# Gated MLP moved from fp32 matmuls to three-term float32r hi/lo products, with split operands held in the attention stacks and the chunk pipeline rescheduled

A Trainium2 kernel in raw Bass, reviewed for correctness before it was run.

## The reference

~~~python
import numpy as np
import jax
import jax.numpy as jnp
def _softmax(x, axis=-1):
    return jax.nn.softmax(x, axis=axis)
def _gelu(x):
    return jax.nn.gelu(x, approximate=True)
def _silu(x):
    return jax.nn.silu(x)
def _sigmoid(x):
    return jax.nn.sigmoid(x)
def _layernorm(x, axis=-1, eps=1e-05):
    m = jnp.mean(x, axis=axis, keepdims=True)
    v = jnp.var(x, axis=axis, keepdims=True)
    return (x - m) / jnp.sqrt(v + eps)
def _scatter_add(tgt, idx, src, axis=0):
    return tgt.at[idx].add(src)
def _segment_sum(src, seg, n):
    return jax.ops.segment_sum(src, seg, n)
kernel_name = 'mk_prb_d1_jaxref_r4_c1e6ea'
def setup_inputs(seed: int=0):
    np.random.seed(seed)
    _w = jnp.asarray
    def _L0_attn_setup():
        import jax, jax.numpy as jnp
        import numpy as np
        B, N, H = (1, 1024, 512)
        NH, HD = (16, H // 16)
        WINDOW = 1024
        EPS = 1e-06
        THETA = 10000.0
        NEG = -1e+30
        def rmsnorm(x, w):
            var = jnp.mean(jnp.square(x.astype(jnp.float32)), axis=-1, keepdims=True)
            return (x * jax.lax.rsqrt(var + EPS)).astype(w.dtype) * w
        def rotate_half(x):
            x1, x2 = (x[..., :x.shape[-1] // 2], x[..., x.shape[-1] // 2:])
            return jnp.concatenate((-x2, x1), axis=-1)
        key = jax.random.key(seed)
        k1, k2, k3 = jax.random.split(key, 3)
        x = jax.random.normal(k1, (B, N, H), dtype=jnp.float32)
        w_qkv = jax.random.normal(k2, (H, 3 * H), dtype=jnp.float32) * (1.0 / np.sqrt(H))
        w_out = jax.random.normal(k3, (H, H), dtype=jnp.float32) * (1.0 / np.sqrt(H))
        q_gamma = jnp.ones((HD,), dtype=jnp.float32)
        k_gamma = jnp.ones((HD,), dtype=jnp.float32)
        return {'x': x, 'w_qkv': w_qkv, 'w_out': w_out, 'q_gamma': q_gamma, 'k_gamma': k_gamma}
    _L0_attn_in = _L0_attn_setup()
    def _L0_ffn_setup():
        import jax, jax.numpy as jnp
        import numpy as np
        CAPACITY = 0.125
        HEAD_DIM = 128
        N_HEADS = 16
        N_KV_HEADS = 8
        ROPE_THETA = 10000.0
        EPS = 1e-06
        def _rms_norm(x, w):
            return x * jax.lax.rsqrt(jnp.mean(x * x, axis=-1, keepdims=True) + EPS) * w
        def _rotate_half(t):
            h = t.shape[-1] // 2
            return jnp.concatenate([-t[..., h:], t[..., :h]], axis=-1)
        key = jax.random.key(seed)
        ks = jax.random.split(key, 12)
        B, T, D = (4, 1024, 512)
        I = 2048
        s = 0.02
        return {'hidden_states': jax.random.normal(ks[0], (B, T, D), jnp.float32), 'w_router': jax.random.normal(ks[1], (D,), jnp.float32) * s, 'wq': jax.random.normal(ks[2], (D, N_HEADS * HEAD_DIM), jnp.float32) * s, 'bq': jnp.zeros((N_HEADS * HEAD_DIM,), jnp.float32), 'wk': jax.random.normal(ks[3], (D, N_KV_HEADS * HEAD_DIM), jnp.float32) * s, 'bk': jnp.zeros((N_KV_HEADS * HEAD_DIM,), jnp.float32), 'wv': jax.random.normal(ks[4], (D, N_KV_HEADS * HEAD_DIM), jnp.float32) * s, 'bv': jnp.zeros((N_KV_HEADS * HEAD_DIM,), jnp.float32), 'wo': jax.random.normal(ks[5], (N_HEADS * HEAD_DIM, D), jnp.float32) * s, 'w_gate': jax.random.normal(ks[6], (D, I), jnp.float32) * s, 'w_up': jax.random.normal(ks[7], (D, I), jnp.float32) * s, 'w_down': jax.random.normal(ks[8], (I, D), jnp.float32) * s, 'ln1_w': jnp.ones((D,), jnp.float32), 'ln2_w': jnp.ones((D,), jnp.float32)}
    _L0_ffn_in = _L0_ffn_setup()
    _d = {'L0_attn_x': _L0_attn_in['x'], 'L0_attn_w_qkv': _L0_attn_in['w_qkv'], 'L0_attn_w_out': _L0_attn_in['w_out'], 'L0_attn_q_gamma': _L0_attn_in['q_gamma'], 'L0_attn_k_gamma': _L0_attn_in['k_gamma'], 'L0_ffn_w_router': _L0_ffn_in['w_router'], 'L0_ffn_wq': _L0_ffn_in['wq'], 'L0_ffn_bq': _L0_ffn_in['bq'], 'L0_ffn_wk': _L0_ffn_in['wk'], 'L0_ffn_bk': _L0_ffn_in['bk'], 'L0_ffn_wv': _L0_ffn_in['wv'], 'L0_ffn_bv': _L0_ffn_in['bv'], 'L0_ffn_wo': _L0_ffn_in['wo'], 'L0_ffn_w_gate': _L0_ffn_in['w_gate'], 'L0_ffn_w_up': _L0_ffn_in['w_up'], 'L0_ffn_w_down': _L0_ffn_in['w_down'], 'L0_ffn_ln1_w': _L0_ffn_in['ln1_w'], 'L0_ffn_ln2_w': _L0_ffn_in['ln2_w']}
    _x0 = _d['L0_attn_x']
    _d['L0_attn_x'] = jax.random.normal(jax.random.fold_in(jax.random.key(seed), 1), (4, 1024, 512), dtype=_x0.dtype)
    del _x0
    return _d
def reference(L0_attn_x, L0_attn_w_qkv, L0_attn_w_out, L0_attn_q_gamma, L0_attn_k_gamma, L0_ffn_w_router, L0_ffn_wq, L0_ffn_bq, L0_ffn_wk, L0_ffn_bk, L0_ffn_wv, L0_ffn_bv, L0_ffn_wo, L0_ffn_w_gate, L0_ffn_w_up, L0_ffn_w_down, L0_ffn_ln1_w, L0_ffn_ln2_w):
    def _L0_attn_ref(x, w_qkv, w_out, q_gamma, k_gamma):
        import jax, jax.numpy as jnp
        import numpy as np
        B, N, H = (1, 1024, 512)
        NH, HD = (16, H // 16)
        WINDOW = 1024
        EPS = 1e-06
        THETA = 10000.0
        NEG = -1e+30
        def rmsnorm(x, w):
            var = jnp.mean(jnp.square(x.astype(jnp.float32)), axis=-1, keepdims=True)
            return (x * jax.lax.rsqrt(var + EPS)).astype(w.dtype) * w
        def rotate_half(x):
            x1, x2 = (x[..., :x.shape[-1] // 2], x[..., x.shape[-1] // 2:])
            return jnp.concatenate((-x2, x1), axis=-1)
        b, n, _ = x.shape
        qkv = jnp.einsum('bnh,hm->bnm', x, w_qkv)
        q, k, v = jnp.split(qkv, 3, axis=-1)
        q = q.reshape(b, n, NH, HD).transpose(0, 2, 1, 3)
        k = k.reshape(b, n, NH, HD).transpose(0, 2, 1, 3)
        v = v.reshape(b, n, NH, HD).transpose(0, 2, 1, 3)
        q = rmsnorm(q, q_gamma)
        k = rmsnorm(k, k_gamma)
        inv_freq = 1.0 / THETA ** (jnp.arange(0, HD, 2, dtype=jnp.float32) / HD)
        t = jnp.arange(n, dtype=jnp.float32)
        freqs = t[:, None] * inv_freq[None, :]
        emb = jnp.concatenate((freqs, freqs), axis=-1)
        cos = jnp.cos(emb)[None, None, :, :]
        sin = jnp.sin(emb)[None, None, :, :]
        q = q * cos + rotate_half(q) * sin
        k = k * cos + rotate_half(k) * sin
        kv_len = k.shape[-2]
        q_idx = jnp.arange(n)[:, None] + (kv_len - n)
        k_idx = jnp.arange(kv_len)[None, :]
        mask = (q_idx >= k_idx) & (q_idx - k_idx <= WINDOW)
        scores = jnp.einsum('bhqd,bhkd->bhqk', q, k) / np.sqrt(HD)
        scores = jnp.where(mask[None, None, :, :], scores, NEG)
        attn = jax.nn.softmax(scores, axis=-1)
        out = jnp.einsum('bhqk,bhkd->bhqd', attn, v)
        out = out.transpose(0, 2, 1, 3).reshape(b, n, H)
        return jnp.einsum('bnh,hm->bnm', out, w_out)
    def _L0_ffn_ref(hidden_states, w_router, wq, bq, wk, bk, wv, bv, wo, w_gate, w_up, w_down, ln1_w, ln2_w):
        import jax, jax.numpy as jnp
        import numpy as np
        CAPACITY = 0.125
        HEAD_DIM = 128
        N_HEADS = 16
        N_KV_HEADS = 8
        ROPE_THETA = 10000.0
        EPS = 1e-06
        def _rms_norm(x, w):
            return x * jax.lax.rsqrt(jnp.mean(x * x, axis=-1, keepdims=True) + EPS) * w
        def _rotate_half(t):
            h = t.shape[-1] // 2
            return jnp.concatenate([-t[..., h:], t[..., :h]], axis=-1)
        B, T, D = hidden_states.shape
        k = max(1, int(T * CAPACITY))
        scores = jnp.einsum('btd,d->bt', hidden_states, w_router)
        _, idx = jax.lax.top_k(scores, k)
        idx = jnp.sort(idx, axis=-1)
        b = jnp.arange(B)[:, None]
        sel = hidden_states[b, idx]
        sel_scores = scores[b, idx]
        S = B * k
        x = sel.reshape(S, D)
        pos = idx.reshape(S)
        inv_freq = 1.0 / ROPE_THETA ** (jnp.arange(0, HEAD_DIM, 2, dtype=jnp.float32) / HEAD_DIM)
        ang = pos.astype(jnp.float32)[:, None] * inv_freq
        cos = jnp.concatenate([jnp.cos(ang), jnp.cos(ang)], axis=-1)[:, None, :]
        sin = jnp.concatenate([jnp.sin(ang), jnp.sin(ang)], axis=-1)[:, None, :]
        h = _rms_norm(x, ln1_w)
        q = (h @ wq + bq).reshape(S, N_HEADS, HEAD_DIM)
        kk = (h @ wk + bk).reshape(S, N_KV_HEADS, HEAD_DIM)
        v = (h @ wv + bv).reshape(S, N_KV_HEADS, HEAD_DIM)
        q = q * cos + _rotate_half(q) * sin
        kk = kk * cos + _rotate_half(kk) * sin
        rep = N_HEADS // N_KV_HEADS
        kk = jnp.repeat(kk, rep, axis=1)
        v = jnp.repeat(v, rep, axis=1)
        att = jnp.einsum('shd,thd->hst', q, kk) / np.sqrt(HEAD_DIM)
        causal = jnp.tril(jnp.ones((S, S), bool))
        att = jnp.where(causal[None], att, jnp.finfo(att.dtype).min)
        att = jax.nn.softmax(att, axis=-1)
        attn_out = jnp.einsum('hst,thd->shd', att, v).reshape(S, N_HEADS * HEAD_DIM) @ wo
        x1 = x + attn_out
        h2 = _rms_norm(x1, ln2_w)
        mlp = jax.nn.silu(h2 @ w_gate) * (h2 @ w_up) @ w_down
        processed = x1 + mlp
        gate = jax.nn.sigmoid(sel_scores).reshape(S, 1)
        gated = gate * processed + (1.0 - gate) * x
        output = hidden_states.at[b, idx].set(gated.reshape(B, k, D))
        return output
    x = L0_attn_x
    xn = _layernorm(x, axis=-1)
    x = x + _L0_attn_ref(xn, L0_attn_w_qkv, L0_attn_w_out, L0_attn_q_gamma, L0_attn_k_gamma) + _L0_ffn_ref(xn, L0_ffn_w_router, L0_ffn_wq, L0_ffn_bq, L0_ffn_wk, L0_ffn_bk, L0_ffn_wv, L0_ffn_bv, L0_ffn_wo, L0_ffn_w_gate, L0_ffn_w_up, L0_ffn_w_down, L0_ffn_ln1_w, L0_ffn_ln2_w)
    return x
_drawn_inputs = setup_inputs
def setup_inputs(seed=0):
    import zlib
    import numpy as np
    out = dict(_drawn_inputs(seed))
    spreads = {'L0_attn_q_gamma': (1.0, 0.6),
     'L0_attn_k_gamma': (1.0, 0.6),
     'L0_ffn_bq': (0.0, 0.8),
     'L0_ffn_bk': (0.0, 0.8),
     'L0_ffn_bv': (0.0, 0.674),
     'L0_ffn_ln1_w': (1.0, 0.6),
     'L0_ffn_ln2_w': (1.0, 0.6)}
    factors = {'L0_ffn_w_router': 3.109,
     'L0_ffn_wq': 8.0,
     'L0_ffn_wk': 8.0,
     'L0_ffn_wv': 7.216,
     'L0_ffn_wo': 4.197,
     'L0_ffn_w_gate': 4.464,
     'L0_ffn_w_up': 4.371,
     'L0_ffn_w_down': 4.383}
    for name, (base, spread) in spreads.items():
        noise = np.random.default_rng([zlib.crc32(name.encode()), seed]).standard_normal(out[name].shape)
        drawn = base * np.exp(spread * noise) if base else spread * noise
        out[name] = jnp.asarray(drawn.astype(out[name].dtype))
    for name, factor in factors.items():
        out[name] = (out[name] * factor).astype(out[name].dtype)
    return out
~~~

## The kernel before

This version passed the check below.

Parts that the change does not touch are left out, as marked.

~~~python
import concourse.bass as bass
from concourse import mybir
from contextlib import ExitStack
P = 128
B, T, D = 4, 1024, 512
NT = T // P
KD = D // P
AH, AD = 16, 32
HG = P // AD
NG = AH // HG
FH, FKV, FD = 16, 8, 128
REP = FH // FKV
SEL = T // 8
S = B * SEL
ST = S // P
FI = 2048
NC = FI // P
CH = 512
LN_EPS, RMS_EPS = 1e-5, 1e-6
NP = AH // 2
STK = 3 * AD
RH = STK
SLOTS = 4
MASKED = -1e30
C_ID, C_ONE, C_MASK, C_TRI, C_IOTA, C_TIE = 0, 128, 256, 768, 896, 1024
C_W = C_TIE + P
FT_W = 4 * (FD // 2)
def build(nc, x_d, w_qkv_d, w_out_d, qg_d, kg_d, wr_d, wq_d, bq_d, wk_d, bk_d, wv_d, bv_d, wo_d,
          wg_d, wu_d, wd_d, ln1_d, ln2_d, const_d, rope_d, frope_d, out_d):
    f32, f32r, bf16 = mybir.dt.float32, mybir.dt.float32r, mybir.dt.bfloat16
    ALU, ACT, AX = mybir.AluOpType, mybir.ActivationFunctionType, mybir.AxisListType
# ... lines 32 to 43 left out
    with ctx:
        ARENA = 53200 - 8 * T - 4 * NT * STK - P
        arena = ctx.enter_context(nc.sbuf_tensor("arena", [P, ARENA], f32))
        qS = [ctx.enter_context(nc.sbuf_tensor(f"q_stack{i}", [P, 2, T], f32r)) for i in range(2)]
        kS = [ctx.enter_context(nc.sbuf_tensor(f"k_stack{i}", [P, 2, T], f32r)) for i in range(2)]
        stack = ctx.enter_context(nc.sbuf_tensor("stack", [P, 2, NT, 2 * STK], f32r))
        ident_r = ctx.enter_context(nc.sbuf_tensor("ident_r", [P, P], f32r))
        psum = ctx.enter_context(nc.psum_tensor("psum", [P, 8, 512], f32))
        def sem(name):
            return ctx.enter_context(nc.semaphore(name))
# ... lines 54 to 156 left out
        bv_b = early.f(FKV * FD)
        ln1_b = early.f(D)
        ln2_b = early.f(D)
        p2m = Place(mlp_at, mlp_end)
        wg_s = [p2m.f(KD, P) for _ in range(2)]
        wu_s = [p2m.f(KD, P) for _ in range(2)]
        wd_s = [p2m.f(D) for _ in range(2)]
        gain = arena[:, p2m.at:p2m.at + ST * D].rearrange("p (t d) -> p t d", d=D)
        eg = p2m.f(2, S)
        sg = p2m.f(2, S)
        aT = p2m.f(2, S)
        zrow = p2m.f(D)
        p3 = Place(rest, ARENA)
        xn = p3.f(NT, D)
        xnT = p3.f(KD, T)
        probT = xnT.rearrange("p k n -> p (k n)").rearrange("p (s h n) -> p s h n", s=SLOTS, h=2)
        roped = p3.f(NT, 2 * D)
        v = p3.f(NT, D)
        oT = p3.f(NG, T)
        xr = xnT.rearrange("p k n -> p (k n)").rearrange("p (t d) -> p t d", d=D)
        qk = p3.f(2 * D)
        ohT = p3.f(T)
        rot = ohT
        top = p3.f(2, 2 * NT)
        top_rows = p3.f(2, P)
# ... lines 182 to 244 left out
        o2_ready = sem("o2_ready")
        wo_ps = sem("wo_ps")
        x1_ready = sem("x1_ready")
        wm_in0 = sem("wm_in0")
        wm_in1 = sem("wm_in1")
        gu_ps = sem("gu_ps")
        eg_ready = sem("eg_ready")
        sg_1 = sem("sg_1")
        sg_2 = sem("sg_2")
        sg_3 = sem("sg_3")
        aT_ready = sem("aT_ready")
        wm_free = sem("wm_free")
        zero_ready = sem("zero_ready")
        mlp_ps = sem("mlp_ps")
        delta_a = sem("delta_a")
        delta_b = sem("delta_b")
        delta_done = sem("delta_done")
        gate_1 = sem("gate_1")
        gate_2 = sem("gate_2")
        gate_3 = sem("gate_3")
        xb_in = sem("xb_in")
        xn_ready = sem("xn_ready")
        xnT_ps = sem("xnT_ps")
        xnT_ready = sem("xnT_ready")
        qk_ps = sem("qk_ps")
# ... lines 270 to 306 left out
        out_done = [sem(f"out_done{i}") for i in range(SLOTS)]
        def wait(eng, semaphore, value):
            if not isinstance(value, int) or value > 0:
                eng.wait_ge(semaphore, value)
        passed = {e.engine: sem(f"passed_{n}") for n, e in (("sync", nc.sync), ("gpsimd", nc.gpsimd), ("vector", nc.vector))}
        def wait_apart(eng, semaphore, value):
            if isinstance(value, int):
                wait(eng, semaphore, value)
            else:
                eng.wait_ge(semaphore, value)
# ... lines 317 to 319 left out
        def _(sp):
# ... lines 321 to 335 left out
            sp.dma_start(bias_rows[FH:FH + FKV, :], bk_d.rearrange("(h d) -> h d", d=FD)).then_inc(f_const_in, 16)
            sp.dma_start(bv_b, bv_d.partition_broadcast(P)).then_inc(f_const_in, 16)
            sp.dma_start(ln1_b, ln1_d.partition_broadcast(P)).then_inc(f_const_in, 16)
            sp.dma_start(ln2_b, ln2_d.partition_broadcast(P)).then_inc(f_const_in, 16)
            with sp.Fori(1, FKV // 2) as i:
                for u in range(2):
                    sp.wait_ge(wo_ps, i * (2 * ST) + (u - 1) * ST + 1)
                    load_heads(i * 2 + u, u)
            def load_mlp(n, u):
                filled = (wm_in0, wm_in1)[u]
                for dst, src in ((wg_s, wg_v), (wu_s, wu_v)):
                    sp.dma_start(dst[u], src[bass.ds(n, 1), :, :, :].rearrange("n p k c -> p (n k) c")).then_inc(filled, 16)
                sp.dma_start(wd_s[u], wd_v[bass.ds(n, 1), :, :].rearrange("n p c -> p (n c)")).then_inc(filled, 16)
            sp.wait_ge(pT2_ready, FKV * REP * ST)
            sp.wait_ge(o2_ps, FKV * REP + 1)
            for u in range(2):
                load_mlp(u, u)
            sp.dma_start(w_out, wout_v).then_inc(late_in, 16)
            sp.wait_ge(wo_ps, FKV * ST + 1)
            sp.dma_start(w_qkv, wqkv_v).then_inc(late_in, 16)
            with sp.Fori(1, NC // 2) as i:
                for u in range(2):
                    sp.wait_ge(wm_free, i * 2 + u - 1 + 1)
                    load_mlp(i * 2 + u, u)
            sp.wait_ge(gu_ps, 2 * NC)
            sp.wait_ge(hT_ps, 2 * ST)
            sp.dma_start(xn, x_v[0, :, :, :]).then_inc(xb_in, 16)
            def batch(b, first):
                sp.wait_ge(xnT_ps, b * NT + NT)
                nb = (b + 1) % B
                sp.dma_start(xn, x_v[bass.ds(nb, 1), :, :, :].rearrange("b p t d -> p (b t) d")).then_inc(xb_in, 16)
                if not first:
                    sp.wait_ge(v_ps, b * NT + NT)
                    outputs(b - 1, True)
                else:
                    rows(b, 0, 0)
                for p in range(NP):
# ... lines 373 to 375 left out
            def rows(b, p, half):
                sp.wait_ge(toprow_ready, (b * NP + p) * 2 + half + 1)
                sp.dma_start(qS[p % 2][RH:RH + 1, half, :].bitcast(f32), top_rows[0:NT, half, :]).then_inc(row_in[half], 16)
            def outputs(b, more):
                for i in range(SLOTS):
# ... lines 381 to 395 left out
        def _(pool):
# ... lines 397 to 413 left out
            for w in range(2):
                g = gam[:, w, :]
                gb = g.unsqueeze(1).to_broadcast([P, NT, AD])
                scale = AD ** -0.5 if w == 0 else 1.0
                pool.tensor_tensor(cosG[:, :, w, :], rope_raw[:, :, 0:AD], gb, ALU.mult).then_inc(rope_ready, 1)
                for h in range(2):
                    o = h * (AD // 2)
                    gr = g[:, AD // 2 - o:AD - o].unsqueeze(1).to_broadcast([P, NT, AD // 2])
                    last = pool.tensor_tensor(sinG[:, :, w, o:o + AD // 2], rope_raw[:, :, AD + o:AD + o + AD // 2], gr, ALU.mult)
                last.then_inc(rope_ready, 1)
            pool.wait_ge(rope_ready, 4)
            pool.tensor_scalar(cosG[:, :, 0, :], cosG[:, :, 0, :], AD ** -0.5, None, ALU.mult)
            pool.tensor_scalar(sinG[:, :, 0, :], sinG[:, :, 0, :], AD ** -0.5, None, ALU.mult).then_inc(rope_ready, 1)
            for n in range(2):
                pool.wait_ge(ss2_ready, ST * (n + 1))
                pool.tensor_scalar(ms2, ss2, 1.0 / D, RMS_EPS, ALU.mult, ALU.add).then_inc(ms2_ready, 1)
                pool.wait_ge(ms2_ready, n + 1)
                pool.tensor_tensor(rs2, ms2, half_neg[:, 0:ST], ALU.pow).then_inc(rs2_ready, 1)
            pool.wait_ge(delta_done, ST)
            qk4 = qk.rearrange("p (w h d) -> p w h d", w=2, d=AD)
            rot4 = rot.rearrange("p (w h d) -> p w h d", w=2, d=AD)
            def outputs(b):
                mean = ln_mean[:, bass.ds(b, 1), :].rearrange("p b t -> p (b t)")
                rstd = ln_rstd[:, bass.ds(b, 1), :].rearrange("p b t -> p (b t)")
                pool.tensor_tensor(out_shift, mean, rstd, ALU.mult).then_inc(shift_ready, 1)
                pool.tensor_copy(out_scale, rstd).then_inc(scale_ready, 1)
                wait_apart(pool, scale_ready, b * 2 + 1)
                wait_apart(pool, shift_ready, b * 2 + 1)
                pool.tensor_scalar(out_scale, out_scale, 1.0, None, ALU.add).then_inc(scale_ready, 1)
                pool.tensor_scalar(out_shift, out_shift, -1.0, None, ALU.mult).then_inc(shift_ready, 1)
            def build(b, p):
                q = b * NP + p
# ... lines 446 to 458 left out
            def batch(b, first):
                if not first:
                    outputs(b - 1)
                def inverse_rms(t):
# ... lines 463 to 466 left out
                    if t >= 2:
                        wait_apart(pool, scaled, k - 2)
                    pool.tensor_scalar(ms3, ss3, 1.0 / AD, RMS_EPS, ALU.mult, ALU.add).then_inc(ms3_ready, 1)
                    pool.wait_ge(ms3_ready, k)
                    pool.tensor_tensor(rs3[:, t % 2, :], ms3, half_neg, ALU.pow).then_inc(rs3_ready, 1)
                inverse_rms(0)
                for t in range(NT):
# ... lines 474 to 476 left out
                    pool.wait_ge(scaled, k)
                    wait(pool, roped_ready, k - 1)
                    for h in range(2):
                        o = h * (AD // 2)
# ... lines 481 to 500 left out
        def _(act):
            def out_pT(n, m):
                h, t = m // ST, m % ST
                act.wait_ge(pT2_ps, n * 8 + m + 1 + 1)
                act.activation(probT2[h][:, 0:t + 1, t * P:(t + 1) * P],
                               psum[:, 4 + m % 2, 0:(t + 1) * P].rearrange("p (j n) -> p j n", n=P), ACT.Copy).then_inc(pT2_ready, 1)
            for started in (p1_gathered, proj_out):
                act.sem_inc(started, 1)
            def score_row(b):
                act.wait_ge(p1_row_ps, b + 1)
                act.activation(s_row, psum[:, 0:2, :].rearrange("p a n -> p (a n)"), ACT.Copy).then_inc(p1_row, 1)
            def gathered(b, last):
                act.wait_ge(p1_gather_ps, b * 3 + 1)
                act.activation(xsel[:, bass.ds(b, 1), :].rearrange("p b d -> p (b d)"), psum[:, 3, :], ACT.Copy).then_inc(p1_gathered, 1)
                if not last:
                    score_row(b + 1)
                act.wait_ge(p1_gather_ps, b * 3 + 2)
                act.activation(tabsel[:, bass.ds(b, 1), :].rearrange("p b d -> p (b d)"), psum[:, 4, 0:FT_W + 1], ACT.Copy).then_inc(p1_gathered, 1)
                act.wait_ge(p1_gather_ps, b * 3 + 3)
                act.activation(onehotT[:, bass.ds(b, 1), :].rearrange("p b t -> p (b t)"),
                               psum[:, 5:7, :].rearrange("p a n -> p (a n)"), ACT.Copy).then_inc(p1_gathered, 1)
            score_row(0)
            with act.Fori(0, B - 1) as b:
                gathered(b, False)
            gathered(B - 1, True)
            act.wait_ge(p1_gathered, 3 * B + 1)
            act.activation(egate, tabsel[:, :, FT_W], ACT.Exp, scale=-1.0).then_inc(gate_1, 1)
            def turn_h(n):
                for t in range(ST):
                    act.wait_ge(hT_ps, n * ST + t + 1)
                    act.activation(hT[:, :, t * P:(t + 1) * P], psum[:, t, :].rearrange("p (k n) -> p k n", k=KD), ACT.Copy).then_inc(hT_ready, 1)
            turn_h(0)
            act.wait_ge(tabT_ps, 1)
            act.activation(cosT, psum[:, 4, :], ACT.Copy).then_inc(tabT_ready, 1)
            act.activation(sinT, psum[:, 5, :], ACT.Copy).then_inc(tabT_ready, 1)
            act.wait_ge(bias_ps, 1)
            act.activation(biasT, psum[:, 6, 0:FH + FKV], ACT.Copy).then_inc(biasT_ready, 1)
            act.wait_ge(biasT_ready, 1)
            with act.Fori(0, FKV // 2) as i:
                for u in range(2):
                    n = i * 2 + u
                    for r in range(REP + 1):
                        act.wait_ge(proj_ps, n * 4 + r + 1)
# ... lines 544 to 547 left out
                        bcol = biasT[:, bass.ds(n * REP + r, 1)] if r < REP else biasT[:, bass.ds(n + FH, 1)]
                        act.activation(raw[:, r % 2, :], psum[:, r % 2, :], ACT.Identity, bias=bcol).then_inc(proj_out, 1)
                    for m in range(REP * ST):
                        w = (m % ST + 1) * P
                        act.wait_ge(s2_low, n * 8 + m + 1)
                        act.activation(prob2[:, m, 0:w], prob2[:, m, 0:w], ACT.Exp, bias=nmax2[:, m:m + 1], scale=-1.0,
                                       accum_out=den2[:, m:m + 1]).then_inc(s2_exp, 1)
                        if m >= 2:
                            out_pT(n, m - 2)
                    out_pT(n, 6)
                    out_pT(n, 7)
            turn_h(1)
            with act.Fori(0, NC // 2) as i:
                for u in range(2):
                    act.wait_ge(gu_ps, i * 4 + 2 * u + 1)
                    act.wait_ge(sg_3, i * 2 + 1)
                    act.activation(eg[:, u, :], psum[:, 2 * u, :], ACT.Exp, scale=-1.0).then_inc(eg_ready, 1)
            act.wait_ge(delta_done, ST)
            act.activation(ident_r[:, :], ident, ACT.Copy).then_inc(ident_ready, 1)
            sq = psum[:, 6:8, :].rearrange("p a n -> p (a n)")
            def user(b, p, kind, arg):
                q = b * NP + p
                bank = BANK[USERS.index((kind, arg))]
                if kind == "turn":
                    w, h, half = arg
                    n = TURNS.index(arg)
                    if n == 0:
                        wait(act, sc_ps, 2 * (q - 1) * NS)
                        wait(act, m_ps, (q - 1) * len(PIECES))
                    act.wait_ge(stackT_ps, q * 8 + n + 1)
                    dst = kS[p % 2][0:RH, h, half * CH:(half + 1) * CH] if w else qS[p % 2][0:RH, half, h * CH:(h + 1) * CH]
                    act.activation(dst, psum[0:RH, bank, :], ACT.Copy).then_inc(stackT_ready, 1)
                if kind == "top":
                    act.wait_ge(topT_ps, q * 2 + arg + 1)
                    wait(act, row_in[arg], q * 16)
                    act.activation(top_rows[0:NT, arg, :].bitcast(f32r), psum[0:NT, bank, 0:P], ACT.Copy, scale=-1.0).then_inc(toprow_ready, 1)
            def repeat_hi(b, p, w):
                q = b * NP + p
# ... lines 586 to 591 left out
            def copy_v(b, t):
                act.wait_ge(v_ps, b * NT + t + 1)
                act.activation(v[:, t, :], psum[:, 4 + t % 2, :], ACT.Copy).then_inc(v_ready, 1)
            def output(b, t, made):
                if t == 0:
                    act.wait_ge(roped_ready, made * NT)
                    act.activation(ohT, onehotT[:, bass.ds(b, 1), :].rearrange("p b t -> p (b t)"), ACT.Copy).then_inc(oh_ready, 1)
                    act.wait_ge(scale_ready, b * 2 + 2)
                    act.wait_ge(shift_ready, b * 2 + 2)
                act.wait_ge(xr_in[t // 2], b * 16 + 16)
                act.activation(xr[:, t, :], xr[:, t, :], ACT.Identity, bias=out_shift[:, t:t + 1],
                               scale=out_scale[:, t:t + 1]).then_inc(xr_ready, 1)
            def batch(b, first):
                wait(act, o_ps, b * NP * NS)
                for t in range(NT):
                    act.wait_ge(xnT_ps, b * NT + t + 1)
                    act.activation(xnT[:, :, t * P:(t + 1) * P], psum[:, 6 + t % 2, :].rearrange("p (k n) -> p k n", k=KD), ACT.Copy).then_inc(xnT_ready, 1)
                for t in range(NT):
                    a = 2 * (t % 2)
# ... lines 611 to 613 left out
                    if t == 0:
                        act.wait_ge(xnT_ready, b * NT + NT)
                    wait(act, ss3_ready, k - 1)
                    act.activation(sq, qkp, ACT.Square).then_inc(qk_sq, 1)
                    for o in V_AFTER[t]:
# ... lines 619 to 651 left out
        def _(pe):
# ... lines 653 to 698 left out
            pe.transpose(psum[:, 6, 0:FH + FKV], bias_rows[0:FH + FKV, :], ident[0:FH + FKV, 0:FH + FKV]).then_inc(bias_ps, 1)
            pe.wait_ge(hT_ready, ST)
            pe.wait_ge(tabT_ready, 2)
            pe.wait_ge(biasT_ready, 1)
            with pe.Fori(0, FKV // 2) as i:
                for u in range(2):
# ... lines 705 to 724 left out
                    def scores(m):
# ... lines 726 to 728 left out
                        pe.matmul(psum[:, 2 + m % 2, 0:(t + 1) * P], qT2[:, h, t * P:(t + 1) * P], kT2[:, 0:(t + 1) * P],
                                  start=True, stop=True).then_inc(s2_ps, 1)
                    def turn(m):
                        t = m % ST
# ... lines 733 to 756 left out
                    pe.wait_ge(o2_ready, n * REP + 2)
                    for t in range(ST):
                        if t >= 2:
                            pe.wait_ge(x1_ready, n * ST + t - 1 + 1)
                        for h in range(REP):
                            last = pe.matmul(psum[:, 7 - t % 2, :], oT2[:, h, t * P:(t + 1) * P], wo_s[u][:, h, :], start=(h == 0), stop=(h == REP - 1))
                        last.then_inc(wo_ps, 1)
            turn_h(1)
            pe.wait_ge(hT_ready, 2 * ST)
            pe.wait_ge(zero_ready, 1)
            for t in range(ST):
                pe.matmul(psum[:, 4 + t, :], zrow[:, 0:P], zrow, start=True, stop=False, skip_group_check=True)
            with pe.Fori(0, NC // 2) as i:
                for u in range(2):
                    pe.wait_ge((wm_in0, wm_in1)[u], i * 48 + 48)
                    pe.wait_ge(aT_ready, i * 2 + 1)
                    for w in range(2):
                        for k in range(KD):
                            last = pe.matmul(psum[:, 2 * u + w, :], (wg_s, wu_s)[w][u][:, k, :], hT[:, k, :], start=(k == 0), stop=(k == KD - 1))
                        last.then_inc(gu_ps, 1)
                for u in range(2):
                    pe.wait_ge(aT_ready, i * 2 + u + 1 + 1)
                    for t in range(ST):
                        last = pe.matmul(psum[:, 4 + t, :], aT[:, u, t * P:(t + 1) * P], wd_s[u], start=False, stop=False, skip_group_check=True)
                    last.then_inc(wm_free, 1)
            for t in range(ST):
                last = pe.matmul(psum[:, 4 + t, :], zrow[:, 0:P], zrow, start=False, stop=True, skip_group_check=True)
            last.then_inc(mlp_ps, 1)
            pe.wait_ge(delta_done, ST)
            pe.wait_ge(late_in, 32)
            pe.wait_ge(kones_ready, 2)
            pe.wait_ge(ident_ready, 1)
            def freed(b, p, u):
                q = b * NP + p
                if u < 3 and p == 0:
                    pe.wait_ge(ss3_ready, b * NT + NT)
                    pe.wait_ge(v_ready, b * NT + NT)
# ... lines 794 to 798 left out
                if kind == "turn":
                    wait(pe, stackT_ready, q * 8 + TURNS.index(arg) + 1)
                if kind == "max":
                    wait(pe, m_seen, q * len(PIECES) + PIECES.index(arg) + 1)
                if kind == "top":
                    wait(pe, toprow_ready, q * 2 + arg + 1)
            def user(b, p, kind, arg):
                q = b * NP + p
# ... lines 807 to 817 left out
                if kind == "max":
                    t, c, h = arg
                    w = min(CH, (t + 1) * P - c * CH)
                    pe.wait_ge(stackT_ready, q * 8 + (4 if t < 4 else 8))
                    pe.matmul(psum[:, bank, 0:w], qS[p % 2][0:RH, t // 4, h * CH + t % 4 * P:h * CH + (t % 4 + 1) * P], kS[p % 2][0:RH, h, c * CH:c * CH + w],
                              start=True, stop=True).then_inc(m_ps, 1)
                if kind == "top":
                    pe.wait_ge(m_seen, q * len(PIECES) + (len(PIECES) if arg else NT))
                    pe.transpose(psum[0:NT, bank, 0:P], top[:, p % 2, arg * NT:(arg + 1) * NT], ident).then_inc(topT_ps, 1)
            def output(b, t, beside=()):
# ... lines 828 to 839 left out
                if t == 0:
                    pe.wait_ge(oh_ready, b + 1)
                pe.matmul(bank, ohT[:, t * P:(t + 1) * P], delta[:, bass.ds(b, 1), :].rearrange("p b d -> p (b d)"), start=False, stop=True).then_inc(y_ps, 1)
                for u in beside[NG:]:
                    user(b + 1, 0, *u)
# ... lines 845 to 858 left out
            def value(b, p, n):
# ... lines 860 to 866 left out
                if j == 0:
                    m = b * 2 * NP + 2 * p + c
                    if p == 0:
                        pe.wait_ge(v_ready, b * NT + NT)
                        wait(pe, y_ready, b * NT)
                    else:
                        pe.wait_ge(oT_ready, m - 1)
# ... lines 874 to 880 left out
            def batch(b, first):
                for t in range(NT):
# ... lines 883 to 885 left out
                    else:
                        wait(pe, toprow_ready, b * NP * 2)
                    for k in range(KD):
                        last = pe.transpose(psum[:, 6 + t % 2, k * P:(k + 1) * P], xn[:, t, k * P:(k + 1) * P], ident)
                    last.then_inc(xnT_ps, 1)
                pe.wait_ge(xnT_ready, b * NT + NT)
                def project_v(t):
                    if t >= 2:
                        pe.wait_ge(v_ready, b * NT + t - 1)
                    else:
                        wait(pe, oT_ready, b * 2 * NP)
                    for k in range(KD):
                        last = pe.matmul(psum[:, 4 + t % 2, :], xnT[:, k, t * P:(t + 1) * P], w_qkv[:, k, 2 * D:3 * D], start=(k == 0), stop=(k == KD - 1))
                    last.then_inc(v_ps, 1)
                for t in range(NT):
                    if t >= 2:
                        pe.wait_ge(scaled, b * NT + t - 1)
                    else:
                        wait(pe, sc_exp, 2 * b * NP * NS)
                    if t == 1:
                        wait(pe, oT_ready, b * 2 * NP)
                    for w in range(2):
                        for k in range(KD):
# ... lines 909 to 927 left out
                            user(b, q, *u)
                value(b, NP - 1, NS - 2)
                value(b, NP - 1, NS - 1)
            batch(0, True)
            with pe.Fori(1, B) as b:
                batch(b, False)
            for t in range(NT):
                output(B - 1, t)
        @block.vector
        def _(dve):
            for started in (rope_done, sg_3, aT_ready, v2_ready, x1_ready,):
                dve.sem_inc(started, 1)
            for i in range(2):
                dve.memset(kS[i][RH:RH + 1, :, :].bitcast(f32), 1.0).then_inc(kones_ready, 1)
            dve.memset(earlier[:, 0:1], 0.0)
            def tile_x(b, t):
                return x_all[:, bass.ds(b * NT + t, 1), :].rearrange("p b d -> p (b d)")
            def tile_stats(b, tiles, arrived, count):
                dve.wait_ge(arrived, count)
                for t in tiles:
                    dve.bn_stats(stats[:, t, :], tile_x(b, t)).then_inc(p1_stats, 1)
            def joined_stats(b):
                wait_apart(dve, p1_stats, b * 2 * NT + NT)
                wait_apart(dve, p1_mean, b * 2 + 1)
                for t in range(NT):
                    dve.bn_aggr(mv[:, t, :], stats[:, t, :]).then_inc(p1_stats, 1)
            def select(b, last):
                dve.wait_ge(p1_rstd, b + 1)
                for t in range(NT):
                    dve.tensor_scalar(tile_x(b, t), tile_x(b, t), mv[:, t, 0:1], rstd1[:, t:t + 1], ALU.subtract, ALU.mult).then_inc(p1_norm, 1)
                for t in range(NT):
                    wait_apart(dve, p1_norm, b * NT + t + 1)
                    if t >= 2:
                        wait_apart(dve, p1_score, b * NT + t - 1)
                    dve.scalar_tensor_tensor(out=s_row[:, (t % 2) * D:(t % 2 + 1) * D], in0=tile_x(b, t), scalar=1.0, in1=wr_b,
                                             op0=ALU.mult, op1=ALU.mult, accum_out=s_col[:, t:t + 1]).then_inc(p1_score, 1)
                if not last:
                    tile_stats(b + 1, range(NT - 3), x_in, b * 16 + 16)
                dve.wait_ge(p1_row, b + 1)
                for t in range(NT):
# ... lines 968 to 972 left out
                    dve.scalar_tensor_tensor(out=junk1[:, 1, 0:P], in0=s_row[:, own], scalar=s_col[:, t:t + 1], in1=tie,
                                             op0=ALU.is_equal, op1=ALU.mult, accum_out=tied[:, t:t + 1]).then_inc(p1_cnt, 1)
                dve.wait_ge(p1_cnt, b * NT + NT)
                dve.tensor_tensor(rank, above, tied, ALU.add).then_inc(p1_rank, 1)
# ... lines 977 to 985 left out
                dve.wait_ge(p1_pos, b + 1)
                dve.scalar_tensor_tensor(out=slot, in0=psum[:, 2, 0:NT], scalar=1.0, in1=chosen, op0=ALU.add, op1=ALU.mult).then_inc(p1_slot, 1)
                dve.wait_ge(p1_slot, b + 1)
                for t in range(NT):
# ... lines 990 to 999 left out
            def norm(src, w_b, n):
                for t in range(ST):
                    dve.tensor_tensor_reduce(hn[:, t, :], src[:, t, :], src[:, t, :], 1.0, 0.0, ALU.mult, ALU.add, ss2[:, t:t + 1]).then_inc(ss2_ready, 1)
                dve.wait_ge(rs2_ready, n + 1)
                for t in range(ST):
                    dve.scalar_tensor_tensor(out=hn[:, t, :], in0=src[:, t, :], scalar=rs2[:, t:t + 1], in1=w_b, op0=ALU.mult, op1=ALU.mult).then_inc(h_ready, 1)
            dve.wait_ge(p1_gathered, 3 * B - 2 + 1)
            dve.wait_ge(f_const_in, 80)
# ... lines 1008 to 1015 left out
            with dve.Fori(0, FKV // 2) as i:
                for u in range(2):
                    n = i * 2 + u
                    for r in range(REP + 1):
# ... lines 1020 to 1022 left out
                        dve.wait_ge(rope_done, n * 3 + r + 1)
                        dve.tensor_tensor(rotd[0:half, :], raw[half:FD, r % 2, :], sinT[half:FD, :], ALU.mult).then_inc(rope_a, 1)
                        dve.tensor_tensor(rotd[half:FD, :], raw[0:half, r % 2, :], sinT[0:half, :], ALU.mult).then_inc(rope_a, 1)
                        if r == 0:
                            dve.wait_ge(s2_ps, n * 8 + 1)
                        dve.tensor_tensor(dst, raw[:, r % 2, :], cosT, ALU.mult).then_inc(rope_a, 1)
                        dve.wait_ge(rope_a, n * 9 + 3 * r + 3)
                        dve.tensor_tensor(dst, dst, rotd, ALU.add).then_inc(rope_done, 1)
# ... lines 1031 to 1034 left out
                    def normalise(m):
# ... lines 1036 to 1038 left out
                        dve.wait_ge(s2_den, n * 8 + m + 1)
                        dve.tensor_scalar(prob2[:, m, 0:w], prob2[:, m, 0:w], rden2[:, m:m + 1], None, ALU.mult).then_inc(s2_prob, 1)
                    for m in range(REP * ST):
                        w = (m % ST + 1) * P
# ... lines 1043 to 1048 left out
                            normalise(m - 1)
                    normalise(REP * ST - 1)
                    for h in range(REP):
                        dve.wait_ge(o2_ps, n * REP + h + 1 + 1)
                        if h == 0:
                            dve.wait_ge(wo_ps, n * ST + 1)
                        dve.tensor_copy(oT2[:, h, :], psum[:, 6, :]).then_inc(o2_ready, 1)
                    for t in range(ST):
                        dve.wait_ge(wo_ps, n * ST + t + 1 + 1)
                        dve.tensor_tensor(x1[:, t, :], psum[:, 7 - t % 2, :], x1[:, t, :], ALU.add).then_inc(x1_ready, 1)
            dve.wait_ge(x1_ready, FKV * ST + 1)
            norm(x1, ln2_b, 1)
            dve.memset(zrow, 0.0).then_inc(zero_ready, 1)
            with dve.Fori(0, NC // 2) as i:
                for u in range(2):
                    n = i * 2 + u
                    dve.wait_ge(eg_ready, n + 1)
                    dve.tensor_scalar(sg[:, u, :], eg[:, u, :], 1.0, None, ALU.add).then_inc(sg_1, 1)
                    dve.wait_ge(sg_1, n + 1)
                    dve.reciprocal(eg[:, u, :], sg[:, u, :]).then_inc(sg_2, 1)
                    dve.wait_ge(sg_2, n + 1)
                    dve.tensor_tensor(sg[:, u, :], psum[:, 2 * u, :], eg[:, u, :], ALU.mult).then_inc(sg_3, 1)
                    dve.wait_ge(sg_3, n + 1 + 1)
                    dve.wait_ge(gu_ps, n * 2 + 2)
                    dve.wait_ge(wm_free, i * 2 + 1)
                    dve.tensor_tensor(aT[:, u, :], psum[:, 2 * u + 1, :], sg[:, u, :], ALU.mult).then_inc(aT_ready, 1)
            dve.wait_ge(mlp_ps, 1)
            for t in range(ST):
                dve.tensor_tensor(x1[:, t, :], psum[:, 4 + t, :], x1[:, t, :], ALU.add).then_inc(delta_a, 1)
            for t in range(ST):
                dve.wait_ge(delta_a, t + 2)
                dve.tensor_tensor(gain[:, t, :], x1[:, t, :], xsel[:, t, :], ALU.subtract).then_inc(delta_b, 1)
            for t in range(ST):
                dve.wait_ge(delta_b, t + 1)
                dve.tensor_scalar(delta[:, t, :], gain[:, t, :], gate[:, t:t + 1], None, ALU.mult).then_inc(delta_done, 1)
            sq = psum[:, 6:8, :].rearrange("p a n -> p (a n)")
            qk3 = qk.rearrange("p (h d) -> p h d", d=AD)
            rot4 = rot.rearrange("p (w h d) -> p w h d", w=2, d=AD)
            qk4 = qk.rearrange("p (w h d) -> p w h d", w=2, d=AD)
            def norm_tile(b, t):
# ... lines 1089 to 1091 left out
                dve.tensor_scalar(xn[:, t, :], xn[:, t, :], ln_mean[:, bass.ds(nb, 1), t], ln_rstd[:, bass.ds(nb, 1), t],
                                  ALU.subtract, ALU.mult).then_inc(xn_ready, 1)
            def user(b, p, kind, arg):
                if kind != "max":
# ... lines 1096 to 1112 left out
                dve.tensor_tensor_reduce(psum[:, bank, 0:w], psum[:, bank, 0:w], mask[:, CH - w:CH], 1.0,
                                         past if c else -3e38, ALU.add, ALU.max, top[:, p % 2, place:place + 1]).then_inc(m_seen, 1)
            def turn_sums(b, p, c):
                m = b * 2 * NP + 2 * p + c
                half = 2 * AD
                dve.wait_ge(o_ps, b * NP * NS + p * NS + (4 if c == 0 else NS))
                wait(dve, oT_ready, m)
                dve.transpose(rden[0:half, :], psum[half:P, 3 + c, :]).then_inc(den_turned, 1)
            def invert_sums(b, p, c):
# ... lines 1122 to 1127 left out
            def divide(b, p, c):
# ... lines 1129 to 1131 left out
                dve.wait_ge(rden_turned, m + 1)
                dve.tensor_tensor(oT[r:r + half, p // 2, c * CH:(c + 1) * CH], psum[0:half, 3 + c, :], rden[0:half, :], ALU.mult).then_inc(oT_ready, 1)
            def output(b, t):
                dve.wait_ge(y_ps, b * NT + t + 1)
                dve.wait_ge(xr_ready, b * NT + t + 1)
                dve.tensor_tensor(xr[:, t, :], psum[:, 3 + t % 2, :], xr[:, t, :], ALU.add).then_inc(y_ready, 1)
            def batch(b, first):
                def sums(t):
                    k = b * NT + t + 1
                    dve.wait_ge(qk_sq, k)
                    wait(dve, ms3_ready, k - 1)
                    dve.tensor_reduce(ss3, sq.rearrange("p (h d) -> p h d", d=AD), AX.X, ALU.add).then_inc(ss3_ready, 1)
                sums(0)
# ... lines 1145 to 1211 left out
STEPS = [(c, j) for c in range(T // CH) for j in range((c + 1) * CH // P)]
NS = len(STEPS)
TURNS = [(w, h, half) for half in range(2) for h in range(2) for w in range(2)]
PIECES = [(t, c, h) for t in range(NT) for c in range(t // 4 + 1) for h in range(2)]
_T, _M = [("turn", a) for a in TURNS], [("max", a) for a in PIECES]
USERS = (_T[:5] + _M[:2] + _T[5:6] + _M[2:4] + _T[6:7] + _M[4:6] + _T[7:] + _M[6:NT + 4] +
         [("top", 0)] + _M[NT + 4:] + [("top", 1)])
BANK = [5 + i % 3 for i in range(len(USERS) - 1)] + [6]
# ... lines 1220 to 1225 left out
V_AFTER = [[], [0], [], [1], [2], [3], [4], [5, 6, 7]]
BESIDE_Y = dealt([0, 3, 5, 5, 5, 5, 5, 5])
BESIDE_STEP = dealt([1, 2, 3, 3, 4, 4, 4, 4, 4, 3, 1, 0])
LEFT_OVER = USERS[33:]
# ... lines 1230 to 1232 left out
BUILD_Y = 6
BUILD_STEP = 3
REPEAT_STEP = (6, 8)
_INS = ["L0_attn_x", "L0_attn_w_qkv", "L0_attn_w_out", "L0_attn_q_gamma", "L0_attn_k_gamma", "L0_ffn_w_router",
# ... lines 1237 to 1258 left out
def kernel(**inputs):
# ... lines 1260 to 1267 left out
    for name, a in given.items():
        arrays[f"in_{name}"] = a
        args.append(nc.dram_tensor(f"in_{name}", a.shape, _mybir.dt.from_np(a.dtype), kind="ExternalInput").ap())
    args.append(nc.dram_tensor("out_y", (B, T, D), _mybir.dt.float32, kind="ExternalOutput").ap())
# ... lines 1272 to 1275 left out
~~~

## The change

The gate, up and down projections of the MLP now run as float32r matmuls. Each operand is split into a rounded high part and a residual low part, and the products hi·hi, hi·lo and lo·hi are accumulated to recover close to fp32 accuracy. ScalarE makes the weights' high parts, GpSimd the low parts, and VectorE splits the hidden activations. The splits live in `qS`, `kS` and `stack`, which are idle until the attention phase, so no SBUF is added. The chunk loop is also software-pipelined, so that gate/up of one chunk runs beside down of the one before.

~~~diff
--- before.py
+++ after.py
@@ -165,8 +165,14 @@
         eg = p2m.f(2, S)
         sg = p2m.f(2, S)
         aT = p2m.f(2, S)
         zrow = p2m.f(D)
+        hS = [qS[i][:, :, :].rearrange("p a n -> p (a n)").rearrange("p (k s) -> p k s", k=KD) for i in range(2)]
+        wguS = [kS[u][:, :, :].rearrange("p a n -> p (a n)").rearrange("p (w i k c) -> p w i k c", w=2, i=2, k=KD) for u in range(2)]
+        stack_flat = stack[:, :, :, :].rearrange("p w t c -> p (w t c)")
+        wdS = [stack_flat[:, u * 2 * D:(u + 1) * 2 * D].rearrange("p (i d) -> p i d", i=2) for u in range(2)]
+        aS = stack_flat[:, 4 * D:4 * D + 2 * S].rearrange("p (i s) -> p i s", i=2)
+        PARTS = [(0, 0), (0, 1), (1, 0)]
         p3 = Place(rest, ARENA)
         xn = p3.f(NT, D)
         xnT = p3.f(KD, T)
         probT = xnT.rearrange("p k n -> p (k n)").rearrange("p (s h n) -> p s h n", s=SLOTS, h=2)
@@ -253,8 +259,15 @@
         sg_2 = sem("sg_2")
         sg_3 = sem("sg_3")
         aT_ready = sem("aT_ready")
         wm_free = sem("wm_free")
+        h_lo = sem("h_lo")
+        gu_hi = sem("gu_hi")
+        gu_lo = sem("gu_lo")
+        wd_hi = sem("wd_hi")
+        wd_lo = sem("wd_lo")
+        aS_hi = sem("aS_hi")
+        aT_made = sem("aT_made")
         zero_ready = sem("zero_ready")
         mlp_ps = sem("mlp_ps")
         delta_a = sem("delta_a")
         delta_b = sem("delta_b")
@@ -344,8 +357,10 @@
             def load_mlp(n, u):
                 filled = (wm_in0, wm_in1)[u]
                 for dst, src in ((wg_s, wg_v), (wu_s, wu_v)):
                     sp.dma_start(dst[u], src[bass.ds(n, 1), :, :, :].rearrange("n p k c -> p (n k) c")).then_inc(filled, 16)
+                if not isinstance(n, int):
+                    sp.wait_ge(wd_lo, n - 1)
                 sp.dma_start(wd_s[u], wd_v[bass.ds(n, 1), :, :].rearrange("n p c -> p (n c)")).then_inc(filled, 16)
             sp.wait_ge(pT2_ready, FKV * REP * ST)
             sp.wait_ge(o2_ps, FKV * REP + 1)
             for u in range(2):
@@ -354,11 +369,10 @@
             sp.wait_ge(wo_ps, FKV * ST + 1)
             sp.dma_start(w_qkv, wqkv_v).then_inc(late_in, 16)
             with sp.Fori(1, NC // 2) as i:
                 for u in range(2):
-                    sp.wait_ge(wm_free, i * 2 + u - 1 + 1)
+                    sp.wait_ge(gu_lo, i * 4 + 2 * u - 2)
                     load_mlp(i * 2 + u, u)
-            sp.wait_ge(gu_ps, 2 * NC)
             sp.wait_ge(hT_ps, 2 * ST)
             sp.dma_start(xn, x_v[0, :, :, :]).then_inc(xb_in, 16)
             def batch(b, first):
                 sp.wait_ge(xnT_ps, b * NT + NT)
@@ -428,8 +442,23 @@
                 pool.wait_ge(ss2_ready, ST * (n + 1))
                 pool.tensor_scalar(ms2, ss2, 1.0 / D, RMS_EPS, ALU.mult, ALU.add).then_inc(ms2_ready, 1)
                 pool.wait_ge(ms2_ready, n + 1)
                 pool.tensor_tensor(rs2, ms2, half_neg[:, 0:ST], ALU.pow).then_inc(rs2_ready, 1)
+            def gu_low(n, u):
+                for w, raw_w in enumerate((wg_s, wu_s)):
+                    wait_apart(pool, gu_hi, 2 * n + w + 1)
+                    pool.tensor_tensor(wguS[u][:, w, 1], raw_w[u], wguS[u][:, w, 0].bitcast(f32), ALU.subtract).then_inc(gu_lo, 1)
+            def wd_low(n, u):
+                wait_apart(pool, wd_hi, n + 1)
+                pool.tensor_tensor(wdS[u][:, 1], wd_s[u], wdS[u][:, 0].bitcast(f32), ALU.subtract).then_inc(wd_lo, 1)
+            gu_low(0, 0)
+            gu_low(1, 1)
+            wd_low(0, 0)
+            with pool.Fori(0, NC // 2 - 1) as i:
+                for u in range(2):
+                    gu_low(i * 2 + u + 2, u)
+                    wd_low(i * 2 + u + 1, 1 - u)
+            wd_low(NC - 1, 1)
             pool.wait_ge(delta_done, ST)
             qk4 = qk.rearrange("p (w h d) -> p w h d", w=2, d=AD)
             rot4 = rot.rearrange("p (w h d) -> p w h d", w=2, d=AD)
             def outputs(b):
@@ -527,9 +556,9 @@
             act.activation(egate, tabsel[:, :, FT_W], ACT.Exp, scale=-1.0).then_inc(gate_1, 1)
             def turn_h(n):
                 for t in range(ST):
                     act.wait_ge(hT_ps, n * ST + t + 1)
-                    act.activation(hT[:, :, t * P:(t + 1) * P], psum[:, t, :].rearrange("p (k n) -> p k n", k=KD), ACT.Copy).then_inc(hT_ready, 1)
+                    act.activation((hT if n == 0 else hS[0])[:, :, t * P:(t + 1) * P], psum[:, t, :].rearrange("p (k n) -> p k n", k=KD), ACT.Copy).then_inc(hT_ready, 1)
             turn_h(0)
             act.wait_ge(tabT_ps, 1)
             act.activation(cosT, psum[:, 4, :], ACT.Copy).then_inc(tabT_ready, 1)
             act.activation(sinT, psum[:, 5, :], ACT.Copy).then_inc(tabT_ready, 1)
@@ -556,13 +585,32 @@
                             out_pT(n, m - 2)
                     out_pT(n, 6)
                     out_pT(n, 7)
             turn_h(1)
-            with act.Fori(0, NC // 2) as i:
+            def gu_high(n, u, loads):
+                act.wait_ge((wm_in0, wm_in1)[u], loads * 48)
+                if not isinstance(n, int):
+                    act.wait_ge(gu_ps, 2 * n - 2)
+                for w, raw_w in enumerate((wg_s, wu_s)):
+                    act.activation(wguS[u][:, w, 0], raw_w[u], ACT.Copy).then_inc(gu_hi, 1)
+            def wd_high(n, u):
+                act.wait_ge(wm_free, n)
+                act.activation(wdS[u][:, 0], wd_s[u], ACT.Copy).then_inc(wd_hi, 1)
+            def expo(n, u):
+                act.wait_ge(gu_ps, 2 * n + 1)
+                act.wait_ge(sg_3, n + 1 - u)
+                act.activation(eg[:, u, :], psum[:, 2 * u, :], ACT.Exp, scale=-1.0).then_inc(eg_ready, 1)
+            gu_high(0, 0, 1)
+            gu_high(1, 1, 1)
+            act.activation(wdS[0][:, 0], wd_s[0], ACT.Copy).then_inc(wd_hi, 1)
+            with act.Fori(0, NC // 2 - 1) as i:
                 for u in range(2):
-                    act.wait_ge(gu_ps, i * 4 + 2 * u + 1)
-                    act.wait_ge(sg_3, i * 2 + 1)
-                    act.activation(eg[:, u, :], psum[:, 2 * u, :], ACT.Exp, scale=-1.0).then_inc(eg_ready, 1)
+                    expo(i * 2 + u, u)
+                    gu_high(i * 2 + u + 2, u, i + 2)
+                    wd_high(i * 2 + u + 1, 1 - u)
+            expo(NC - 2, 0)
+            wd_high(NC - 1, 1)
+            expo(NC - 1, 1)
             act.wait_ge(delta_done, ST)
             act.activation(ident_r[:, :], ident, ACT.Copy).then_inc(ident_ready, 1)
             sq = psum[:, 6:8, :].rearrange("p a n -> p (a n)")
             def user(b, p, kind, arg):
@@ -765,21 +813,33 @@
             pe.wait_ge(hT_ready, 2 * ST)
             pe.wait_ge(zero_ready, 1)
             for t in range(ST):
                 pe.matmul(psum[:, 4 + t, :], zrow[:, 0:P], zrow, start=True, stop=False, skip_group_check=True)
-            with pe.Fori(0, NC // 2) as i:
-                for u in range(2):
-                    pe.wait_ge((wm_in0, wm_in1)[u], i * 48 + 48)
-                    pe.wait_ge(aT_ready, i * 2 + 1)
-                    for w in range(2):
-                        for k in range(KD):
-                            last = pe.matmul(psum[:, 2 * u + w, :], (wg_s, wu_s)[w][u][:, k, :], hT[:, k, :], start=(k == 0), stop=(k == KD - 1))
-                        last.then_inc(gu_ps, 1)
-                for u in range(2):
-                    pe.wait_ge(aT_ready, i * 2 + u + 1 + 1)
-                    for t in range(ST):
-                        last = pe.matmul(psum[:, 4 + t, :], aT[:, u, t * P:(t + 1) * P], wd_s[u], start=False, stop=False, skip_group_check=True)
-                    last.then_inc(wm_free, 1)
+            def gate_up(n, u):
+                pe.wait_ge(gu_lo, 2 * n + 2)
+                wait(pe, aT_made, n - 1)
+                for w in range(2):
+                    for k in range(KD):
+                        for a, b in PARTS:
+                            last = pe.matmul(psum[:, 2 * u + w, :], wguS[u][:, w, a, k, :], hS[b][:, k, :], start=(k == 0 and a + b == 0), stop=(k == KD - 1 and a == 1))
+                    last.then_inc(gu_ps, 1)
+            def down(n, u):
+                pe.wait_ge(aT_ready, n + 1 + 1)
+                pe.wait_ge(wd_lo, n + 1)
+                for t in range(ST):
+                    for a, b in PARTS:
+                        last = pe.matmul(psum[:, 4 + t, :], aS[:, a, t * P:(t + 1) * P], wdS[u][:, b, :], start=False, stop=False, skip_group_check=True)
+                last.then_inc(wm_free, 1)
+            pe.wait_ge(h_lo, ST)
+            gate_up(0, 0)
+            gate_up(1, 1)
+            down(0, 0)
+            with pe.Fori(1, NC // 2) as i:
+                gate_up(i * 2, 0)
+                down(i * 2 - 1, 1)
+                gate_up(i * 2 + 1, 1)
+                down(i * 2, 0)
+            down(NC - 1, 1)
             for t in range(ST):
                 last = pe.matmul(psum[:, 4 + t, :], zrow[:, 0:P], zrow, start=False, stop=True, skip_group_check=True)
             last.then_inc(mlp_ps, 1)
             pe.wait_ge(delta_done, ST)
@@ -936,10 +996,8 @@
         @block.vector
         def _(dve):
             for started in (rope_done, sg_3, aT_ready, v2_ready, x1_ready,):
                 dve.sem_inc(started, 1)
-            for i in range(2):
-                dve.memset(kS[i][RH:RH + 1, :, :].bitcast(f32), 1.0).then_inc(kones_ready, 1)
             dve.memset(earlier[:, 0:1], 0.0)
             def tile_x(b, t):
                 return x_all[:, bass.ds(b * NT + t, 1), :].rearrange("p b d -> p (b d)")
             def tile_stats(b, tiles, arrived, count):
@@ -1057,8 +1115,12 @@
                         dve.wait_ge(wo_ps, n * ST + t + 1 + 1)
                         dve.tensor_tensor(x1[:, t, :], psum[:, 7 - t % 2, :], x1[:, t, :], ALU.add).then_inc(x1_ready, 1)
             dve.wait_ge(x1_ready, FKV * ST + 1)
             norm(x1, ln2_b, 1)
+            for t in range(ST):
+                part = slice(t * P, (t + 1) * P)
+                dve.wait_ge(hT_ready, ST + t + 1)
+                dve.tensor_tensor(hS[1][:, :, part], psum[:, t, :].rearrange("p (k n) -> p k n", k=KD), hS[0][:, :, part].bitcast(f32), ALU.subtract).then_inc(h_lo, 1)
             dve.memset(zrow, 0.0).then_inc(zero_ready, 1)
             with dve.Fori(0, NC // 2) as i:
                 for u in range(2):
                     n = i * 2 + u
@@ -1069,11 +1131,17 @@
                     dve.wait_ge(sg_2, n + 1)
                     dve.tensor_tensor(sg[:, u, :], psum[:, 2 * u, :], eg[:, u, :], ALU.mult).then_inc(sg_3, 1)
                     dve.wait_ge(sg_3, n + 1 + 1)
                     dve.wait_ge(gu_ps, n * 2 + 2)
-                    dve.wait_ge(wm_free, i * 2 + 1)
-                    dve.tensor_tensor(aT[:, u, :], psum[:, 2 * u + 1, :], sg[:, u, :], ALU.mult).then_inc(aT_ready, 1)
+                    dve.tensor_tensor(aT[:, u, :], psum[:, 2 * u + 1, :], sg[:, u, :], ALU.mult).then_inc(aT_made, 1)
+                    dve.wait_ge(aT_made, n + 1)
+                    dve.wait_ge(wm_free, n + 1)
+                    dve.tensor_copy(aS[:, 0, :], aT[:, u, :]).then_inc(aS_hi, 1)
+                    dve.wait_ge(aS_hi, n + 1)
+                    dve.tensor_tensor(aS[:, 1, :], aT[:, u, :], aS[:, 0, :].bitcast(f32), ALU.subtract).then_inc(aT_ready, 1)
             dve.wait_ge(mlp_ps, 1)
+            for i in range(2):
+                dve.memset(kS[i][RH:RH + 1, :, :].bitcast(f32), 1.0).then_inc(kones_ready, 1)
             for t in range(ST):
                 dve.tensor_tensor(x1[:, t, :], psum[:, 4 + t, :], x1[:, t, :], ALU.add).then_inc(delta_a, 1)
             for t in range(ST):
                 dve.wait_ge(delta_a, t + 2)
~~~

## The check

The check is the build for the chip, then a run in the instruction-level simulator with its race detector on. The run must end, and the outputs must be finite and agree with the reference within bounds. The ways it can end:

A. it passes
B. a data race: two accesses to the same memory (SBUF, PSUM or DRAM) that nothing orders, a PSUM bank conflict among them
C. a semaphore race: a wait that different increments can meet, or an increment or clear that is not ordered with a wait and can change what the wait sees
D. deadlock or hang: instructions wait on each other for ever, whether the build finds the cycle, the simulator stops, or the run times out
E. NaN or inf turns up in an output or on the way
F. wrong values: finite, but they differ from the reference by more than the check allows
G. a read of memory that was never written or still holds another tile's data, or an access out of bounds
H. the build refuses the kernel: no space, an operand or instruction that the hardware rules do not allow, or a check of the builder such as low-precision accumulation
I. the chip stops the program with an error

## The review, before the run

Notation by chunk n, with u = n mod 2: G and D are PE `gate_up` and `down`. H and W are ACT `gu_high` and `wd_high`, E is `expo`. L and WL are Pool `gu_low` and `wd_low`.

**Initial counts.** `dve.wait_ge(wm_free, n + 1)` at n=0 would hang if `wm_free` started at zero. The old code waited `i * 2 + 1` on its first trip, and SP waited `i * 2 + u - 1 + 1`. With no initial increment, the load of chunk 3 would need D2, which needs chunk 3. So a starting 1 must come from omitted lines, and D(n) leaves n+2. `aT_ready` and `sg_3` visibly start at 1.

**Raw weights.**
- The load of chunk n into `wg_s`/`wu_s` waits `gu_lo >= i*4+2*u-2` = 2n-2, which is L(n-2). L waits `gu_hi`, so ACT's reads are covered too.
- `wd_s` waits `wd_lo >= n-1`, which is WL(n-2).
- H waits `loads * 48`, the full count. The next load on that semaphore follows L(n-2), hence that wait, so two rounds never mix.

**Split weights.**
- H(n) overwrites `wguS[u]` after `gu_ps >= 2n-2`, which is G(n-2). L follows through `gu_hi`, and G(n) waits `gu_lo >= 2n+2`.
- W(n) waits `wm_free >= n`, which is D(n-2), the last reader of `wdS[u]`. D(n) waits `wd_lo >= n+1`.
- Totals are `gu_hi` and `gu_lo` 32, `wd_hi` and `wd_lo` 16. Prologue, seven trips and tail cover chunks 0 to 15 once each.

**Activations.** `aS` has one slot. DVE rewrites it after `wm_free >= n+1`, which is D(n-1). The low half waits `aS_hi`, and D waits `aT_ready >= n+2`. `aT` is now private to DVE.

**PSUM.**
- Banks 0–3: G(n) waits `aT_made >= n-1`, so DVE has finished chunk n-2. ACT's read comes earlier, through `eg_ready`.
- The new DVE read of bank t follows `hT_ready >= ST+t+1`, and PE waits `h_lo >= ST` before G0. No bank has two engines at once.
- Banks 4–7 keep the zero-matmul start and `start=False` accumulation. In G, start falls only on k=0, hi·hi, and stop only on the twelfth matmul.

**Deadlock.**
- PE runs G0 G1 D0 [G2 D1 G3 D2]…D15.
- ACT runs H0 H1 W0 [E0 H2 W1 E1 H3 W2]…E14 W15 E15.
- Pool runs L0 L1 WL0 [L2 WL1 L3 WL2]…WL15.
- The tight spot is `wd_s` of chunk n, which needs WL(n-2). W(n-2) precedes H(n) on ACT, and WL(n-2) precedes L(n) on Pool. E(n) needs at most sg(n-1), whose E precedes it. No cycle appears.

**Borrowed tensors.**
- `hS` fills 2048 of `qS`, and `wguS` is 2·2·4·128 = 2048 of `kS`. `wdS` plus `aS` fills `stack` exactly, at 3072.
- The ones row of `kS` would now be overwritten, so its memset moved behind `mlp_ps`. PE still waits `kones_ready, 2`, after `delta_done`.
- Attention writers of `qS`, `kS` and `stack` follow `delta_done` or PE work behind it.

**Least trusted place.** SP drops `sp.wait_ge(gu_ps, 2 * NC)` before the early DMA into `xn`; only `hT_ps` remains.
- The old waits did not cover the last `wd_s`, `aT`, `x1` or `zrow` reads, so `xn` cannot lie over those.
- `xn` is 4096 floats, exactly `hn` plus `hT`, which matches one old wait for each. `hT` is no longer read in the MLP, and its earlier reads precede the second transposes in PE order.
- If `xn` instead covered `wg_s`/`wu_s`, this would be a race. The allocator lines are not shown.

**Dtypes and numerics.** Every float32r operand of the MLP matmuls is written by an instruction with float32r output. The low part is computed against the rounded high part through `bitcast(f32)`. The dropped lo·lo term is negligible. Shapes match: [P,4,128] for gate/up and [P,512] for down. Every split is written before it is read.

Chances: A 81, B 6, C 1, D 3, E 1, F 3, G 1, H 3, I 1.

Forecast: A

## The result

The version passed the check.

## Which parts matter

Each of these was run through the same check:

- the change without its part at lines 531 to 564 (from `act.activation(hT[:, :, t * P:(t + 1) * P], psum[:, t, :].rearrange("p`) of the kernel before: read memory that it had not written, or went out of bounds ("RuntimeError: Attempt to read data for sbuf tensor q_stack0 (id: 7) accessed memory that's uninitialized")
- the change without its part at lines 769 to 941 (from `with pe.Fori(0, NC // 2) as i:`) of the kernel before: failed with a data race ("RaceCondition: Single-core race (core 0) / WRITE(arena) without proper synchronization with prior op READ(arena) which is PE instruction #782, but this WRITE is only synchronized with PE instructions through #777. The current op is SDMA packets on HWDGE queue of SP (qSPDynamicHW) engines 0,1,2,3,4,5,6,7,8,9,10,11,12,13,14,15 (#53 on engine 0). / Prior Instruction I-5166 :  PE Matmult wait:S[aT_ready]>=R[PE_tmp_5163] out=[dt.float32@psum_set:[[4096, 128], [1, 512]]] in=[dt.float32@arena_set+16224:[[41808, 128], [1, 512]], dt.float32@arena_set+20320:[[4180")
- the change without its part at lines 1061 to 1076 (from `dve.memset(zrow, 0.0).then_inc(zero_ready, 1)`) of the kernel before: deadlocked ("DeadlockException: Deadlock detected! / simulate(): machine quiescent with 8 timeline(s) still parked — deadlock: /   core 0 I-11812: parked on SemWait { wait: SyncWait { sync_type: semaphore, id: 161, ant_name: Some("eg_ready"), wait_mode: sem_ge_reg, wait_value: None, wait_reg: Some("DVE_tmp_11809") }, receive_overhead_ns: 7 }")

## Why

The change gives the gate, up and down matmuls new operand buffers, and each reuse of a buffer waits, directly or through a chain of waits, for its last reader.

**Split hidden state.** ACT's `turn_h(1)` fills `hS[0]`. DVE fills `hS[1]` after `dve.wait_ge(hT_ready, ST + t + 1)`, and PE starts after `pe.wait_ge(h_lo, ST)`.
- With ACT's part left out, the run read unwritten `q_stack0`. The transposes went into `hT` while `hT_ready` still counted. PE could not be the reader, because `gate_up` needs `gu_lo`, which needs the missing `gu_hi`. That leaves DVE's subtraction.
- With DVE's part left out, nothing increments `h_lo`. In code order, PE stops at `pe.wait_ge(h_lo, ST)`, ahead of `gate_up(0, 0)`. ACT's `expo(0, 0)` then waits for `gu_ps`, and DVE's old loop waits for `eg_ready`, where the tool found it parked. The holder is the missing `h_lo` increment.

**Raw weights.** SP refills `wg_s` and `wu_s` after `gu_lo >= 2n-2`, and `wd_s` after `wd_lo >= n-1`. These counts cover ACT and Pool, not PE. They are right only because PE no longer reads the raw weights. The early `xn` load, which lost its `gu_ps` wait, leans in the same way on PE no longer reading whatever `xn` overlaps.
- With PE's old loop restored, the run raced. An SP write to `arena` met a PE matmul that waits on `aT_ready`, with two arena operands.
- Only the old loop has such matmuls. In the new PE code the only MLP operand left in the arena is `zrow`, whose matmuls have no such wait.
- That part also restored the early `kS` memset, so the run is not a test of the memset's place.

**Split weights.** `gu_high(n)` waits `gu_ps >= 2n-2`, the end of `gate_up(n-2)` on the same `wguS[u]`. `wd_high(n)` waits `wm_free >= n`. Given the starting 1, that is the end of `down(n-2)`. PE reads after `gu_lo >= 2n+2` and `wd_lo >= n+1`, and each low part comes after its high part.

**Single-slot `aS`.** DVE waits `wm_free >= n+1`, the end of `down(n-1)`, before it rewrites either half. The old count `i * 2 + 1` would give `n` at u=1. That allows the rewrite while `down(n-1)` may still be reading (not run).

**PSUM.** Before `gate_up(n)` rewrites banks 2u and 2u+1, `wait(pe, aT_made, n - 1)` shows that DVE has finished reading chunk n-2 from those banks. In each gate or up group, start falls on the first of twelve matmuls and stop on the last. Down accumulates in banks 4 to 7 with `start=False`, behind one zero matmul per bank. The Trainium skill's PSUM page says that a first matmul clears the status bits of its own bank only, so gate and up starts leave these sums alone.

**Order of work.** PE issues `down(n-1)` after `gate_up(n)`. After `expo(n)` ACT takes the gate and up high parts of chunk n+2 and the down high part of chunk n+1, as far as those chunks exist, and Pool follows ACT's order. The passing run found no cycle.

**Ones row.** `wguS[u]` covers all of `kS[u]`, row `RH` included, so the memset had to move behind the MLP's use of `kS`; it now follows the wait on `mlp_ps`. Left early, the row would be overwritten (not run).

**Not settled.** The lines that give `wm_free` its starting 1 and that place `xn` are left out. The pass shows that both fit. The need for all three products was not run.

## On a chip

The pass rests on the simulator's float32r arithmetic; nothing shown says how closely the chip's rounding of the high parts and its three products agree with it. The run times of the new ACT, Pool and PE schedule are also open, and nothing shown measures them.

## The review in hindsight

The forecast was right. What decided it was taking each reuse back to its last reader with numbers, for example "`wm_free >= n+1`, which is D(n-1)", and then writing out the PE, ACT and Pool orders to look for a cycle. The inference that `wm_free` must start at 1 was sound: it came from the old DVE and SP waits, and the run that ended bears it out.

The place it trusted least was the dropped `sp.wait_ge(gu_ps, 2 * NC)`. The code closes that doubt where `xn` overlaps `hT`, since the gate and up matmuls now read `hS`. The race with the old PE loop shows that SP's new waits depend on PE no longer reading the arena operands. The review noted that `hT` is no longer read. It did not say as plainly that the refill waits on `gu_lo` and `wd_lo` are safe for the same reason, namely that PE has left the raw weights as well.

## What to carry to other kernels

When operands move to new staging copies, check that every refill wait names the new last reader, and that no engine which the wait does not cover still reads the raw buffer. Here the new load waits raced as soon as the old matmuls were put back. Check too that each stage both writes the new copy and raises the new semaphore: a stage left behind gave an unwritten read where the old count still rose, and a deadlock where the new count never came.
